# A change to a kernel

A Trainium2 kernel in raw Bass. Each change is traced through the code before it is run; then its result is given, and at the end why.

## The inputs

From the reference program:

~~~python
kernel_name = 'mk_adj_resnorm_d2_adj_r2_2effc1'
_drawn_inputs = setup_inputs
def setup_inputs(seed: int=0):
    np.random.seed(seed)
    _w = jnp.asarray
    def _rec_inputs():
        import jax
        import jax.numpy as jnp
        _gk = jax.random.key(seed)
        x = -0.000929 + 1 * jax.random.normal(jax.random.fold_in(_gk, 1), (8192, 64), jnp.float32)
        _w = (1.0 + jnp.arange(8192, dtype=jnp.float32)) ** (-0.5)
        _w = _w / _w.mean()
        _pij = jnp.clip(0.00195312 * _w[:, None] * _w[None, :], 0.0, 1.0)
        _a = jax.random.uniform(jax.random.fold_in(_gk, 2), (8192, 8192)) < _pij
        _a = jnp.logical_or(_a, jnp.eye(8192, dtype=bool))
        _af = _a.astype(jnp.float32)
        _af = _af * jax.random.uniform(jax.random.fold_in(_gk, 3), (8192, 8192), jnp.float32, 0.05, 1)
        adj = _af
        return (x, adj)
    x, adj = _rec_inputs()
    def _L0_gnn_setup():
        import jax, jax.numpy as jnp
        import numpy as np
        P_DROP = 0.1
        key = jax.random.key(seed)
        k1, k2, k3 = jax.random.split(key, 3)
        N, D = (8192, 64)
        x = jax.random.normal(k1, (N, D), dtype=jnp.float32)
        adj = jax.random.uniform(k2, (N, N), dtype=jnp.float32)
        u = jax.random.uniform(k3, (N, D), dtype=jnp.float32)
        return {'x': x, 'adj': adj, 'u': u}
    _L0_gnn_all = _L0_gnn_setup()
    _L0_gnn_in = {k: v for k, v in _L0_gnn_all.items() if k in ('u',)}
    del _L0_gnn_all
    def _L1_gnn_setup():
        import jax, jax.numpy as jnp
        import numpy as np
        N, D_IN, D_OUT = (8192, 64, 64)
        AVG_DEG = 32.0
        L2_EPS = 1e-12
        key = jax.random.key(seed)
        kx, ka, kw, kb = jax.random.split(key, 4)
        X = jax.random.normal(kx, (N, D_IN), dtype=jnp.float32)
        adj = (jax.random.uniform(ka, (N, N)) < AVG_DEG / N).astype(jnp.float32)
        bound = 1.0 / np.sqrt(2 * D_IN)
        W = jax.random.uniform(kw, (2 * D_IN, D_OUT), dtype=jnp.float32, minval=-bound, maxval=bound)
        b = jax.random.uniform(kb, (D_OUT,), dtype=jnp.float32, minval=-bound, maxval=bound)
        return {'X': X, 'adj': adj, 'W': W, 'b': b}
    _L1_gnn_all = _L1_gnn_setup()
    _L1_gnn_in = {k: v for k, v in _L1_gnn_all.items() if k in ('W', 'b')}
    del _L1_gnn_all
    return {'x': x, 'adj': adj, 'L0_gnn_u': _L0_gnn_in['u'], 'L1_gnn_W': _L1_gnn_in['W'], 'L1_gnn_b': _L1_gnn_in['b']}
def setup_inputs(seed=0):
    import zlib
    import numpy as np
    out = dict(_drawn_inputs(seed))
    spreads = {}
    factors = {'L1_gnn_b': 3.594}
    for name, (base, spread) in spreads.items():
        noise = np.random.default_rng([zlib.crc32(name.encode()), seed]).standard_normal(out[name].shape)
        drawn = base * np.exp(spread * noise) if base else spread * noise
        out[name] = jnp.asarray(drawn.astype(out[name].dtype))
    for name, factor in factors.items():
        out[name] = (out[name] * factor).astype(out[name].dtype)
    return out
~~~

## The kernel

This version passes the check below. Parts that the changes do not touch are left out, as marked.

~~~python
from collections import namedtuple
from contextlib import ExitStack
import concourse.bass as bass
from concourse import mybir
N, D, P = 8192, 64, 128
BLK = 512
TPB = BLK // P
NB = N // BLK
P_DROP = 0.1
LN_EPS = 1e-5
L2_EPS = 1e-12
SLOTS = 18
KEPT = 12
DEFER = 13
AHEAD = 8
EARLY = 1
RUN = 2
CHUNKS = 4
HEAD = 4
# ... lines 20 to 25 stand in the diff
    return i % 2
def up_halves(k, ev):
    return {"U": (0, 1, 0, 1), "L": (1 - low_half(k),) * TPB, "CU": (1,) * TPB}.get(ev[0], ())
Use = namedtuple("Use", "i j slot loads")
def keep_in_sbuf():
    def stay(i, j):
        return range(i, j + 1 if j < DEFER else NB)
    kept, live = set(), [0] * NB
    for i, j in sorted(((i, j) for i in range(NB) for j in range(i, NB)), key=lambda b: (len(stay(*b)), b)):
        if all(live[s] < KEPT for s in stay(i, j)):
            kept.add((i, j))
            for s in stay(i, j):
                live[s] += 1
    return kept
def spread(*lists):
    at = [((n - n % RUN + 0.5) / len(ls), m, x) for m, ls in enumerate(lists) for n, x in enumerate(ls)]
    return [x for _, _, x in sorted(at, key=lambda e: e[:2])]
def early_rows(k):
    return range(k + 1, k + 1 + EARLY_ROWS.get(k, 0))
def mix(one, two):
    at = [((n + 0.5) / len(ls), m, x) for m, ls in enumerate((one, two)) for n, x in enumerate(ls)]
    return [x for _, _, x in sorted(at, key=lambda e: e[:2])]
def step_events(k):
    if k == 0:
        return [("U", j) for j in range(NB)]
    kept = keep_in_sbuf()
    wide = [("U", j) for j in range(k, NB) if (k, j) not in kept]
    band = [("U", j) for j in range(k, NB) if (k, j) in kept]
# ... lines 54 to 56 left out
    if pairs and k % 2:
        pairs[0] = ("CU",) + pairs[0][1:] + ((band or wide).pop()[1],)
    free = spread(wide, low)
# ... lines 60 to 62 left out
    if early:
        return free[:HEAD] + mix(early, free[HEAD:] + hot[:1] + cold + hot[1:] + spread(band, [("L", k - 1)]))
    return head + hot[:1] + spread(rest, cold, hot[1:]) + spread(band, [("L", k - 1)])
def closing_order():
    return [NB // 2 - 2, NB // 2 - 1] + list(range(NB // 2 - 3, -1, -1))
def blocks_of(k, ev):
    if ev[0] in "UL":
        return [(k, ev[1])]
    if ev[0] == "E":
        return [(ev[1], ev[2])]
    rows = [i for i in (2 * ev[1], 2 * ev[1] + 1) if i <= ev[2]]
    return [(i, ev[2]) for i in rows] + ([(k, ev[3])] if ev[0] == "CU" else [])
def closing_groups(m):
    return [[(i, j) for i in (2 * m, 2 * m + 1) if i <= j] for j in range(max(DEFER, 2 * m), NB)]
def plan():
    kept = keep_in_sbuf()
    groups = [blocks_of(k, ev) for k in range(NB) for ev in step_events(k)]
    groups += [g for m in closing_order() for g in closing_groups(m)]
# ... lines 81 to 87 stand in the diff
            if b not in held:
                slot = min((s for s in range(SLOTS) if free_at[s] is not None and free_at[s] <= begin),
                           key=lambda s: (free_at[s], s))
                loads.append((b[0], b[1], slot, free_at[slot]))
                loads_in[slot] += 1
# ... lines 93 to 103 stand in the diff
    ACT = mybir.ActivationFunctionType
    AX = mybir.AxisListType
# ... lines 106 to 112 stand in the diff
    for k in range(NB):
        for ev in events[k]:
            n += len(blocks_of(k, ev))
            if ev[0] in ("C", "CU"):
                group_end.append(n)
            if ev[0] == "E":
                ahead_end.append(n)
            elif ev[0] != "C":
                end = n
        step_end.append(end)
    for m in order:
        n += sum(len(g) for g in closing_groups(m))
        group_end.append(n)
    with ExitStack() as ctx:
        def sb(name, shape):
            return ctx.enter_context(nc.sbuf_tensor(name, shape, fp32))
        def sem(name):
            return ctx.enter_context(nc.semaphore(name))
        adj_slots = sb("adj_slots", [P, SLOTS, TPB, BLK])
        feats = sb("feats", [P, N // P, 2 * D])
        agg2 = sb("agg2", [P, PAIRS, BLK])
        closing_operands = sb("closing_operands", [P, TPB, BLK])
        norm_scratch = sb("norm_scratch", [P, BLK])
        agg1 = sb("agg1", [P, BLK])
        stat = sb("stat", [P, 8, PT])
# ... lines 138 to 152 stand in the diff
                    for n, i in enumerate(sorted(ROWS_AHEAD))}
# ... lines 154 to 159 stand in the diff
        slot_loaded = [sem(f"slot_loaded{s}") for s in range(SLOTS)]
        xu_loaded = [sem(f"xu_loaded{c}") for c in range(CHUNKS)]
# ... lines 162 to 167 stand in the diff
        block_used = sem("block_used")
        up_out = sem("up_out")
        low_out = sem("low_out")
        ahead_out = sem("ahead_out")
        nat_done = sem("nat_done")
        nat_read = sem("nat_read")
        ln_var = sem("ln_var")
        ln_std = sem("ln_std")
        x1_ready = sem("x1_ready")
        col_out = sem("col_out")
        x1t_done = sem("x1t_done")
# ... lines 179 to 192 stand in the diff
        @block.sync
        def _(sp):
            def load_xu(c):
                part = slice(c * CT * D, (c + 1) * CT * D)
                sp.dma_start(x_stage[:, part], x[:, part]).then_inc(xu_loaded[c], 16)
                sp.dma_start(u_stage[:, part], u[:, part]).then_inc(xu_loaded[c], 16)
            load_xu(0)
            staged = True
            for n, (i, j, slot, used) in enumerate(loads):
                if staged and slot >= SLOTS - STAGE:
                    sp.wait_ge(xd_ready, 2 * CHUNKS)
                    staged = False
                if used:
                    sp.wait_ge(block_used, used)
# ... lines 207 to 237 stand in the diff
                tiles = slice(c * CT, (c + 1) * CT)
                part = slice(c * CT * D, (c + 1) * CT * D)
                act.wait_ge(masked, c + 1)
                nc.scalar.activation(feats[:, tiles, 0:D], u_stage[:, part].rearrange("p (t d) -> p t d", d=D),
                                     ACT.Copy, scale=1.0 / (1.0 - P_DROP)).then_inc(xd_ready, 1)
                nc.scalar.copy(feats[:, tiles, D:2 * D],
                               x_stage[:, part].rearrange("p (t d) -> p t d", d=D)).then_inc(xd_ready, 1)
            flushed = [0]
            begun = set()
            def keep_ahead(i):
                low = slice(low_half(i) * D, (low_half(i) + 1) * D)
                up = slice((1 - low_half(i)) * D, (2 - low_half(i)) * D)
                if i not in begun:
                    begun.add(i)
                    act.wait_ge(block_used, ahead_end[flushed[0]])
# ... lines 253 to 259 stand in the diff
                low = slice(low_half(k) * D, (low_half(k) + 1) * D)
                act.wait_ge(block_used, step_end[k])
                if k >= 1:
                    act.wait_ge(nat_done, k)
                if k in ROWS_AHEAD:
                    nc.scalar.copy(agg1[low, :], UP[k % 2][low, :]).then_inc(up_out, 1)
                else:
                    nc.scalar.copy(agg1[:, :], UP[k % 2]).then_inc(up_out, 2)
                    if k >= 1:
                        nc.scalar.copy(agg2[low, k // 2, :], LOW[k % 2]).then_inc(low_out, 1)
# ... lines 270 to 290 stand in the diff
            act.wait_ge(stored, 16 * PAIRS)
        @block.vector
        def _(dve):
            did = [0]
            def then(ins):
                did[0] += 1
                ins.then_inc(dve_did, 1)
                dve.wait_ge(dve_did, did[0])
            def wide(a, t):
                return a.unsqueeze(2).to_broadcast([P, t, D])
            def mask(c):
                part = slice(c * CT * D, (c + 1) * CT * D)
                dve.wait_ge(xu_loaded[c], 32)
                nc.vector.scalar_tensor_tensor(out=u_stage[:, part], in0=u_stage[:, part], scalar=P_DROP,
                                               in1=x_stage[:, part], op0=ALU.is_ge,
                                               op1=ALU.mult).then_inc(masked, 1)
# ... lines 307 to 321 stand in the diff
                                                    op0=ALU.mult, op1=ALU.add))
                then(nc.vector.tensor_tensor(sq, h, h, ALU.mult))
                then(nc.vector.tensor_reduce(total, sq, AX.X, ALU.add))
            def norm_rows(k):
                tiles = slice(k * TPB, (k + 1) * TPB)
                h = work
                agg = NAT.rearrange("p (t d) -> p t d", d=D)
                dve.wait_ge(nat_done, k + 1)
                dve.wait_ge(xd_ready, 2 * CHUNKS)
                if k >= 1:
                    dve.wait_ge(x1_ready, k)
                nc.vector.tensor_tensor(h, agg, feats[:, tiles, D:2 * D], ALU.add).then_inc(nat_read, 1)
                dve.wait_ge(nat_read, k + 1)
                then(nc.vector.memset(feats[:, tiles, D:D + 1], 1.0))
                centre_and_square(h, squares, stat[:, 0, 0:TPB], TPB)
                nc.vector.tensor_scalar(stat[:, 2, 0:TPB], stat[:, 0, 0:TPB], 1.0 / D, LN_EPS, ALU.mult,
                                        ALU.add).then_inc(ln_var, 1)
                dve.wait_ge(ln_std, k + 1)
                then(nc.vector.reciprocal(stat[:, 5, 0:TPB], stat[:, 3, 0:TPB]))
                then(nc.vector.tensor_tensor(lead[:, tiles], h[:, :, 0], stat[:, 5, 0:TPB], ALU.mult))
                nc.vector.tensor_tensor(feats[:, tiles, D + 1:2 * D], h[:, :, 1:D],
                                        stat[:, 5, 0:TPB].unsqueeze(2).to_broadcast([P, TPB, D - 1]),
                                        ALU.mult).then_inc(x1_ready, 1)
            def add_column(m, j):
# ... lines 346 to 348 left out
                dve.wait_ge(block_used, group_end[g])
                if row >= 1:
                    dve.wait_ge(low_out, row)
                else:
                    dve.wait_ge(consts_made, 1)
                if g:
                    dve.wait_ge(col_out, g)
                nc.vector.tensor_tensor(agg2[0:top, m, :], COL[g % 2][0:top, :], agg2[0:top, m, :],
                                        ALU.add).then_inc(col_out, 1)
# ... lines 358 to 360 left out
            def add_ahead(i):
                low = slice(low_half(i) * D, (low_half(i) + 1) * D)
                up = slice((1 - low_half(i)) * D, (2 - low_half(i)) * D)
                if i in begun:
                    dve.wait_ge(block_used, ahead_end[flushed[0]])
                    dve.wait_ge(ahead_out, 2 * flushed[0])
                    nc.vector.tensor_tensor(up_ahead[i], AHEAD_OUT[up, :], up_ahead[i],
                                            ALU.add).then_inc(ahead_out, 1)
                    nc.vector.tensor_tensor(agg2[low, i // 2, :], AHEAD_OUT[low, :], agg2[low, i // 2, :],
                                            ALU.add).then_inc(ahead_out, 1)
                begun.add(i)
                flushed[0] += 1
            def join_ahead(k):
                low = slice(low_half(k) * D, (low_half(k) + 1) * D)
                up = slice((1 - low_half(k)) * D, (2 - low_half(k)) * D)
                dve.wait_ge(block_used, step_end[k])
                dve.wait_ge(nat_done, k)
                dve.wait_ge(ahead_out, 2 * flushed[0])
                nc.vector.tensor_tensor(agg1[up, :], UP[k % 2][up, :], up_ahead[k], ALU.add).then_inc(up_out, 1)
                nc.vector.tensor_tensor(agg2[low, k // 2, :], LOW[k % 2], agg2[low, k // 2, :],
                                        ALU.add).then_inc(low_out, 1)
            mask(0)
            for k in range(NB):
                for e, ev in enumerate(events[k]):
                    if e == EARLY and k >= 1:
                        norm_rows(k - 1)
                    if ev[0] in ("C", "CU"):
                        add_column(ev[1], ev[2])
                    elif ev[0] == "E":
# ... lines 390 to 396 stand in the diff
            norm_rows(NB - 1)
# ... lines 398 to 423 stand in the diff
                nc.vector.scalar_tensor_tensor(out=rows_work, in0=wide(stat[:, 3, :], PT), scalar=-1.0 / D,
                                               in1=rows_work, op0=ALU.mult, op1=ALU.add).then_inc(centred, 1)
            def finish(q):
                dve.wait_ge(squared, q + 1)
                then(nc.vector.tensor_reduce(stat[:, 3, :], rows_squares, AX.X, ALU.add))
# ... lines 429 to 437 stand in the diff
            def close_columns(q):
                g, m = grouped[0], order[q]
                dve.wait_ge(block_used, group_end[g])
                dve.wait_ge(col_out, grouped_in_steps)
                dve.wait_ge(low_out, NB - 1)
                if q >= 2:
                    dve.wait_ge(z_done, q - 1)
                nc.vector.tensor_tensor(operands[q % 2][0:D, 0, :], COL[g % 2][0:D, :], agg2[0:D, m, :],
                                        ALU.add).then_inc(agg_ready, 1)
# ... lines 447 to 458 stand in the diff
        def _(pe):
            use = iter(uses)
            grouped = [0]
            ahead = [0]
            known = [0]
            def x1_known(j):
                if j >= known[0]:
                    known[0] = j + 1
                    pe.wait_ge(x1_ready, j + 1)
            def arrived(v):
                pe.wait_ge(slot_loaded[v.slot], 16 * v.loads)
                return adj_slots[:, v.slot]
            def up(k, v, halves, seen, todo):
                blk = arrived(v)
                if v.i == 0 and v.j % (NB // CHUNKS) == 0:
                    pe.wait_ge(xd_ready, 2 * (v.j // (NB // CHUNKS)) + 2)
                for t, h in enumerate(halves):
                    todo[h] -= 1
                    yield nc.tensor.matmul(UP[k % 2][h * D:(h + 1) * D, :], feats[:, v.j * TPB + t, 0:D],
                                           blk[:, t, :], start=not seen[h], stop=not todo[h])
# ... lines 479 to 484 stand in the diff
                                           blk[:, t, :], start=not seen[h], stop=last and t == TPB - 1)
                    seen[h] = True
            def turn_back(k):
                pe.wait_ge(up_out, 2 * (k + 1))
                if k >= 1:
                    pe.wait_ge(nat_read, k)
                else:
                    pe.wait_ge(consts_made, 1)
                for c in range(TPB):
                    for h in range(2):
                        nodes = slice(c * P + h * D, c * P + (h + 1) * D)
                        done = nc.tensor.matmul(NAT[h * D:(h + 1) * D, c * D:(c + 1) * D], agg1[:, nodes],
                                                ident_two[:, :], start=True, stop=True)
                done.then_inc(nat_done, 1)
            for k in range(NB):
                if k >= 3:
                    pe.wait_ge(low_out, k - 2)
# ... lines 502 to 507 left out
                lows, lows_todo = 0, TPB * sum(ev[0] == "L" for ev in events[k])
                for e, ev in enumerate(events[k]):
                    if e == EARLY and k >= 1:
                        turn_back(k - 1)
                    if ev[0] == "U":
                        for done in up(k, next(use), up_halves(k, ev), seen, todo):
                            pass
                        done.then_inc(block_used, 1)
                    elif ev[0] == "L":
                        v = next(use)
                        x1_known(v.j)
                        for t, _ in enumerate(up(k, v, up_halves(k, ev), seen, todo)):
                            done = nc.tensor.matmul(LOW[k % 2], feats[:, v.j * TPB + t, D:2 * D],
                                                    adj_slots[:, v.slot, t, :],
                                                    start=not lows, stop=lows == lows_todo - 1)
                            lows += 1
                        done.then_inc(block_used, 1)
                    elif ev[0] == "E":
# ... lines 526 to 531 left out
                        for t in range(TPB):
                            nc.tensor.matmul(AHEAD_OUT[(1 - low) * D:(2 - low) * D, :], feats[:, v.j * TPB + t, 0:D],
                                             blk[:, t, :], start=t == 0, stop=t == TPB - 1)
                            done = nc.tensor.matmul(AHEAD_OUT[low * D:(low + 1) * D, :],
                                                    feats[:, v.j * TPB + t, D:2 * D],
                                                    blk[:, t, :], start=t == 0, stop=t == TPB - 1)
                        done.then_inc(block_used, 1)
                        ahead[0] += 1
                    else:
                        g = grouped[0]
                        vs = [next(use) for _ in range(len(blocks_of(k, ev)))]
                        x1_known(ev[2])
                        if g >= 2:
                            pe.wait_ge(col_out, g - 1)
                        fresh = [False, False]
                        one = column(COL[g % 2], vs[0], fresh, True)
                        two = (up(k, vs[1], up_halves(k, ev), seen, todo) if ev[0] == "CU"
                               else column(COL[g % 2], vs[1], fresh, True))
                        for done_one, done in zip(one, two):
                            pass
                        done_one.then_inc(block_used, 1)
                        done.then_inc(block_used, 1)
                        grouped[0] += 1
# ... lines 555 to 591 stand in the diff
                turn_x1(q)
                g = grouped[0]
                if q >= 2:
                    pe.wait_ge(agg_ready, 2 * (q - 1))
                else:
                    pe.wait_ge(col_out, in_steps - 1 + q)
                fresh = [False, False]
                ended = 0
                for pair in closing_groups(m):
                    j = pair[0][1]
                    vs = [next(use) for _ in pair]
                    x1_known(j)
                    runs = [column(COL[g % 2], v, fresh, j == NB - 1) for v in vs]
                    for dones in zip(*runs):
# ... lines 606 to 619 stand in the diff
    import concourse.bacc as bacc
    from concourse.bass_utils import run_bass_kernel_spmd
    def by_tiles(a):
        return np.ascontiguousarray(np.asarray(a).reshape(N // P, P, D).transpose(1, 0, 2)).reshape(P, -1)
    nc = bacc.Bacc("TRN2", target_bir_lowering=False, num_devices=1)
    arrays = {
        "x": by_tiles(x),
        "adj": np.ascontiguousarray(
            np.asarray(adj).reshape(NB, BLK, NB, TPB, P).transpose(0, 2, 4, 3, 1)),
        "u": by_tiles(L0_gnn_u),
        "w": np.ascontiguousarray(L1_gnn_W),
        "b": np.ascontiguousarray(L1_gnn_b),
    }
    args = [nc.dram_tensor(f"in_{name}", a.shape, mybir.dt.float32, kind="ExternalInput").ap()
            for name, a in arrays.items()]
    out = nc.dram_tensor("out", (P, N // P * D), mybir.dt.float32, kind="ExternalOutput").ap()
    graph_layers_kernel(nc, *args, out)
    r = run_bass_kernel_spmd(nc, [{f"in_{name}": a for name, a in arrays.items()}], core_ids=[0])
    got = r.results[0]["out"]
    return np.ascontiguousarray(got.reshape(P, N // P, D).transpose(1, 0, 2)).reshape(N, D)
~~~

## The check

Each version is built for the chip and then run in the instruction-level simulator with its race detector on. The run must end, and the outputs must be finite and agree with the reference within bounds. A version can fail by a data race, a semaphore race, a deadlock, NaN or inf, wrong values, a read of memory that it has not written, or a refusal by the build. The simulator fills memory that was never written with NaN and refuses most reads of bytes that still belong to an earlier tile.

## Change 1, to the kernel above

~~~diff
--- before.py
+++ after.py
@@ -20,6 +20,8 @@
 EARLY_ROWS = {1: 8, 2: 7, 3: 4}
 STAGE = 4
 SHORT = 1
+SPREAD_BY_PE = (0, 5, 6, 7)
+W_STEP = 4
 XU_AFTER = (2, 4, 6)
 ROWS_AHEAD = {i for k in EARLY_ROWS for i in range(k + 1, k + 1 + EARLY_ROWS[k])}
 def low_half(i):
@@ -81,7 +83,7 @@
     order = [b for g in groups for b in g]
     last = {b: n for n, b in enumerate(order)}
     free_at, loads_in = [0] * SLOTS, [0] * SLOTS
-    held, uses, loads = {}, [], []
+    held, uses, loads, diag = {}, [], [], []
     for group in groups:
         begin = len(uses)
         for b in group:
@@ -93,11 +95,13 @@
                 free_at[slot] = None
                 held[b] = slot
             slot = held[b]
+            if b[0] == b[1] and len(diag) == b[0]:
+                diag.append((slot, len(uses) + 1))
             uses.append(Use(b[0], b[1], slot, loads_in[slot]))
         for n, b in enumerate(group):
             if begin + n == last[b] or b not in kept:
                 free_at[held.pop(b)] = begin + n + 1
-    return uses, loads
+    return uses, loads, diag
 def graph_layers_kernel(nc: bass.Bass, x: bass.AP, adj: bass.AP, u: bass.AP, w: bass.AP, b: bass.AP, out: bass.AP):
     fp32 = mybir.dt.float32
     ALU = mybir.AluOpType
@@ -106,7 +110,7 @@
     PAIRS = NB // 2
     PT = 2 * TPB
     CT = N // P // CHUNKS
-    uses, loads = plan()
+    uses, loads, diag = plan()
     events = [step_events(k) for k in range(NB)]
     order = closing_order()
     step_end, group_end, ahead_end, n = [], [], [], 0
@@ -138,15 +142,17 @@
         lead = sb("lead", [P, N // P])
         ident = sb("ident", [P, P])
         ident_two = sb("ident_two", [P, D])
-        w_par = sb("w_par", [P, 2, 2 * D + 1])
+        w_par = sb("w_par", [P, 2, D + 1])
+        pick = sb("pick", [P, 2, D])
         w_lead = sb("w_lead", [P, 2, D])
         psum = ctx.enter_context(nc.psum_tensor("psum", [P, 8, BLK], fp32))
         UP = [psum[:, 0, :], psum[:, 2, :]]
         LOW = [psum[h * D:(h + 1) * D, 1 + 2 * h, :] for h in range(2)]
         COL = [psum[:, 4, :], psum[:, 5, :]]
         NAT = psum[:, 6, 0:TPB * D]
-        DEG = psum[:, 6, TPB * D:TPB * D + PT]
-        X1T = psum[:, 7, :]
+        X1T = [psum[:, 7, :], psum[:, 1, :]]
+        Z_BANKS = [(0, 3), (2, 6)]
+        DEG = [psum[:, 0, :], psum[:, 2, :]]
         AHEAD_OUT = psum[:, 7, :]
         operands = [closing_operands[:, 0:2, :], closing_operands[:, 2:4, :]]
         up_ahead = {i: closing_operands[(1 - low_half(i)) * D:(2 - low_half(i)) * D, n // 2, :]
@@ -154,6 +160,7 @@
         work, squares = (norm_scratch[:, n * TPB * D:(n + 1) * TPB * D].rearrange("p (t d) -> p t d", d=D)
                          for n in range(2))
         rows_work, rows_squares = (feats[:, n * PT:(n + 1) * PT, 0:D] for n in range(2))
+        spread_deg = [norm_scratch, agg1]
         results = [agg2[:, m, :].rearrange("p (t d) -> p t d", d=D) for m in range(PAIRS)]
         x_stage = adj_slots[:, SLOTS - STAGE:SLOTS - STAGE // 2].rearrange("p s t n -> p (s t n)")
         u_stage = adj_slots[:, SLOTS - STAGE // 2:].rearrange("p s t n -> p (s t n)")
@@ -162,6 +169,9 @@
         w_loaded = sem("w_loaded")
         w_shifted = sem("w_shifted")
         bias_loaded = sem("bias_loaded")
+        diag_ready = sem("diag_ready")
+        deg_sent = sem("deg_sent")
+        deg_out = sem("deg_out")
         masked = sem("masked")
         xd_ready = sem("xd_ready")
         consts_made = sem("consts_made")
@@ -179,14 +189,16 @@
         x1t_out = sem("x1t_out")
         z_done = sem("z_done")
         z_read = sem("z_read")
-        deg_read = sem("deg_read")
         agg_ready = sem("agg_ready")
+        positive = sem("positive")
         sq_ready = sem("sq_ready")
         norm_ready = sem("norm_ready")
         centred = sem("centred")
         squared = sem("squared")
         result_ready = sem("result_ready")
         stored = sem("stored")
+        scaled = sem("scaled")
+        own_copied = sem("own_copied")
         made = sem("made")
         dve_did = sem("dve_did")
         block = ctx.enter_context(nc.Block())
@@ -207,31 +219,23 @@
                 sp.dma_start(adj_slots[:, slot], adj[i, j]).then_inc(slot_loaded[slot], 16)
                 if n in XU_AFTER:
                     load_xu(1 + XU_AFTER.index(n))
-                if n == 8:
-                    for par in range(2):
-                        own, agg = (1 - par) * D, par * D
-                        sp.wait_ge(consts_made, 1)
-                        sp.dma_start(w_par[agg:agg + D, par, 0:D], w[D:2 * D, :]).then_inc(w_loaded, 16)
-                        sp.dma_start(w_par[own:own + D, par, 0:D], w[D:2 * D, :]).then_inc(w_loaded, 16)
-                        sp.dma_start(w_par[own:own + D, par, D:2 * D], w[0:D, :]).then_inc(w_loaded, 16)
-                    sp.dma_start(w_lead[:, 0, :], w[D, :].partition_broadcast(P)).then_inc(w_loaded, 16)
-                    sp.dma_start(w_lead[:, 1, :], w[0, :].partition_broadcast(P)).then_inc(w_loaded, 16)
-                if n == 8 + NB:
-                    sp.wait_ge(w_shifted, 5)
-                    for par in range(2):
-                        own = (1 - par) * D
-                        sp.dma_start(w_par[own:own + 1, par, D:2 * D], b.unsqueeze(0)).then_inc(bias_loaded, 16)
         @block.gpsimd
         def _(pool):
             nc.gpsimd.memset(ident[:, :], 0.0).then_inc(made, 1)
             nc.gpsimd.memset(w_par[:, :, :], 0.0).then_inc(made, 1)
             nc.gpsimd.memset(agg2[0:D, 0, :], 0.0).then_inc(made, 1)
-            pool.wait_ge(made, 3)
+            nc.gpsimd.memset(pick[:, :, :], 0.0).then_inc(made, 1)
+            pool.wait_ge(made, 4)
             nc.gpsimd.affine_select(out=ident[:, :], in_=ident[:, :], compare_op=ALU.not_equal, fill=1.0,
                                     base=0, pattern=[[-1, P]], channel_multiplier=1).then_inc(made, 1)
-            pool.wait_ge(made, 4)
+            pool.wait_ge(made, 5)
             nc.gpsimd.tensor_tensor(ident_two[:, :], ident[:, 0:D], ident[:, D:2 * D],
                                     ALU.add).then_inc(consts_made, 1)
+            for slot, used in diag:
+                pool.wait_ge(block_used, used)
+                for t in range(TPB):
+                    square = adj_slots[:, slot, t, t * P:(t + 1) * P]
+                    nc.gpsimd.tensor_tensor(square, square, ident[:, :], ALU.add).then_inc(diag_ready, 1)
         @block.scalar
         def _(act):
             for c in range(CHUNKS):
@@ -253,7 +257,25 @@
                     nc.scalar.copy(up_ahead[i], AHEAD_OUT[up, :]).then_inc(ahead_out, 1)
                     nc.scalar.copy(agg2[low, i // 2, :], AHEAD_OUT[low, :]).then_inc(ahead_out, 1)
                 flushed[0] += 1
+            def load_weights():
+                act.wait_ge(consts_made, 1)
+                for par in range(2):
+                    agg = slice(par * D, (par + 1) * D)
+                    own = slice((1 - par) * D, (2 - par) * D)
+                    act.dma_start(w_par[agg, par, 0:D], w[D:2 * D, :]).then_inc(w_loaded, 16)
+                    act.dma_start(w_lead[agg, par, :], w[D, :].partition_broadcast(D)).then_inc(w_loaded, 16)
+                    act.dma_start(w_par[own, par, 0:D], w[0:D, :]).then_inc(w_loaded, 16)
+                    act.dma_start(w_lead[own, par, :], w[0, :].partition_broadcast(D)).then_inc(w_loaded, 16)
+            def load_bias():
+                act.wait_ge(w_shifted, 1)
+                for par in range(2):
+                    own = (1 - par) * D
+                    act.dma_start(w_par[own:own + 1, par, 0:D], b.unsqueeze(0)).then_inc(bias_loaded, 16)
             for k in range(NB):
+                if k == W_STEP:
+                    load_weights()
+                if k == W_STEP + 4:
+                    load_bias()
                 for ev in events[k]:
                     if ev[0] == "E":
                         keep_ahead(ev[1])
@@ -270,21 +292,48 @@
                 act.wait_ge(ln_var, k + 1)
                 nc.scalar.activation(stat[:, 3, 0:TPB], stat[:, 2, 0:TPB], ACT.Sqrt).then_inc(ln_std, 1)
             def finish(q):
+                first, second = Z_BANKS[q % 2]
+                z = psum[:, first:second + 1:second - first, 0:TPB * (D + 1)].rearrange("p r (c w) -> p r c w", w=D + 1)
+                act.wait_ge(z_done, q + 1)
+                nc.scalar.activation(rows_work.rearrange("p (r c) d -> p r c d", c=TPB), z[:, :, :, 0:D],
+                                     ACT.Relu).then_inc(positive, 1)
                 act.wait_ge(sq_ready, 2 * q + 1)
                 nc.scalar.activation(stat[:, 1, :], stat[:, 0, :], ACT.Sqrt).then_inc(norm_ready, 1)
                 act.wait_ge(centred, q + 1)
                 nc.scalar.activation(rows_squares, rows_work, ACT.Square).then_inc(squared, 1)
                 act.wait_ge(sq_ready, 2 * q + 2)
                 nc.scalar.activation(stat[:, 5, :], stat[:, 4, :], ACT.Sqrt).then_inc(norm_ready, 1)
-                act.wait_ge(result_ready, q + 1)
+                if q < PAIRS - 1:
+                    act.wait_ge(result_ready, q + 1)
+                    for t in range(PT):
+                        nc.scalar.activation(results[order[q]][:, t, :], rows_work[:, t, :], ACT.Copy,
+                                             scale=stat[:, 6, t:t + 1]).then_inc(scaled, 1)
+                    act.wait_ge(scaled, PT * (q + 1))
+                else:
+                    act.wait_ge(result_ready, q + 1)
                 act.dma_start(out[:, order[q] * PT * D:(order[q] + 1) * PT * D],
                               agg2[:, order[q], :]).then_inc(stored, 16)
-            for q, m in enumerate(order):
+            def send_degree(q):
+                act.wait_ge(agg_ready, 2 * q + 2)
+                if q >= 2:
+                    act.wait_ge(x1t_out, 2 * (q - 1))
+                for par in range(2):
+                    agg = par * D
+                    own = slice((1 - par) * D, (2 - par) * D)
+                    act.dma_start(spread_deg[q % 2][own, :],
+                                  operands[q % 2][agg:agg + 1, par, :].unsqueeze(1).to_broadcast([1, D, BLK])).then_inc(deg_sent, 16)
+            def copy_own(q):
                 act.wait_ge(x1t_done, q + 1)
                 if q >= 2:
                     act.wait_ge(z_done, q - 1)
-                nc.scalar.copy(operands[q % 2][D:2 * D, 0, :], X1T[D:2 * D, :]).then_inc(x1t_out, 1)
-                nc.scalar.copy(operands[q % 2][0:D, 1, :], X1T[0:D, :]).then_inc(x1t_out, 1)
+                for par in range(2):
+                    own = slice((1 - par) * D, (2 - par) * D)
+                    nc.scalar.copy(operands[q % 2][own, par, :], X1T[q % 2][own, :]).then_inc(own_copied, 1)
+            for q in range(PAIRS):
+                if q not in SPREAD_BY_PE:
+                    send_degree(q)
+                else:
+                    copy_own(q)
                 if q >= 1:
                     finish(q - 1)
             finish(PAIRS - 1)
@@ -307,15 +356,13 @@
             grouped = [0]
             def shift_weights():
                 dve.wait_ge(consts_made, 1)
-                for half in range(2):
-                    nc.vector.memset(w_par[half * D:half * D + 1, :, 2 * D:], 1.0).then_inc(w_shifted, 1)
+                for par in range(2):
+                    agg, own = par * D, (1 - par) * D
+                    then(nc.vector.memset(w_par[own:own + 1, par, D:], 1.0))
+                    then(nc.vector.memset(pick[agg:agg + 1, par, :], 1.0))
                 dve.wait_ge(w_loaded, 8 * 16)
-                lead2 = w_lead[:, 0, :].unsqueeze(1).to_broadcast([P, 2, D])
-                nc.vector.tensor_tensor(w_par[:, :, 0:D], w_par[:, :, 0:D], lead2, ALU.subtract).then_inc(w_shifted, 1)
-                for par in range(2):
-                    own = slice((1 - par) * D, (2 - par) * D)
-                    nc.vector.tensor_tensor(w_par[own, par, D:2 * D], w_par[own, par, D:2 * D], w_lead[own, 1, :],
-                                            ALU.subtract).then_inc(w_shifted, 1)
+                nc.vector.tensor_tensor(w_par[:, :, 0:D], w_par[:, :, 0:D], w_lead[:, :, :],
+                                        ALU.subtract).then_inc(w_shifted, 1)
             def centre_and_square(h, sq, total, t):
                 then(nc.vector.tensor_reduce(total, h, AX.X, ALU.add))
                 then(nc.vector.scalar_tensor_tensor(out=h, in0=wide(total, t), scalar=-1.0 / D, in1=h,
@@ -390,7 +437,7 @@
                         add_ahead(ev[1])
                     if k == 0 and e in XU_AFTER:
                         mask(1 + XU_AFTER.index(e))
-                if k == 0:
+                if k == W_STEP + 2:
                     shift_weights()
                 if k in ROWS_AHEAD:
                     join_ahead(k)
@@ -398,26 +445,21 @@
             def normalise(q):
                 m = order[q]
                 tiles = slice(m * PT, (m + 1) * PT)
-                z = psum[:, 2 * (q % 2):2 * (q % 2) + 2, :].rearrange("p r (c w) -> p (r c) w", w=2 * D)
+                first, second = Z_BANKS[q % 2]
+                z = psum[:, first:second + 1:second - first, 0:TPB * (D + 1)].rearrange("p r (c w) -> p r c w", w=D + 1)
                 own = feats[:, tiles, D + 1:2 * D]
+                floor = stat[:, 7, :].rearrange("p (r c) -> p r c", c=TPB)
                 dve.wait_ge(z_done, q + 1)
-                if q >= 1:
-                    dve.wait_ge(result_ready, q)
-                nc.vector.tensor_scalar(stat[:, 7, :], DEG, 1.0, None, ALU.max).then_inc(deg_read, 1)
-                dve.wait_ge(deg_read, q + 1)
-                then(nc.vector.reciprocal(stat[:, 7, :], stat[:, 7, :]))
-                then(nc.vector.tensor_tensor(rows_work, z[:, :, 0:D], wide(stat[:, 7, :], PT), ALU.mult))
-                nc.vector.tensor_tensor(rows_work, z[:, :, D:2 * D], rows_work, ALU.add).then_inc(z_read, 1)
+                nc.vector.tensor_scalar(floor, z[:, :, :, D], L2_EPS, None, ALU.mult).then_inc(z_read, 1)
+                dve.wait_ge(positive, q + 1)
+                then(nc.vector.tensor_tensor(rows_squares, rows_work, rows_work, ALU.mult))
+                then(nc.vector.tensor_reduce(stat[:, 0, :], rows_squares, AX.X, ALU.add))
                 dve.wait_ge(z_read, q + 1)
-                then(nc.vector.scalar_tensor_tensor(out=rows_squares, in0=rows_work, scalar=0.0,
-                                                    in1=rows_work, op0=ALU.max, op1=ALU.mult))
-                then(nc.vector.tensor_reduce(stat[:, 0, :], rows_squares, AX.X, ALU.add))
-                nc.vector.tensor_scalar(stat[:, 0, :], stat[:, 0, :], L2_EPS * L2_EPS, None,
-                                        ALU.max).then_inc(sq_ready, 1)
+                then(nc.vector.tensor_tensor(stat[:, 7, :], stat[:, 7, :], stat[:, 7, :], ALU.mult))
+                nc.vector.tensor_tensor(stat[:, 0, :], stat[:, 0, :], stat[:, 7, :], ALU.max).then_inc(sq_ready, 1)
                 dve.wait_ge(norm_ready, 2 * q + 1)
                 then(nc.vector.reciprocal(stat[:, 2, :], stat[:, 1, :]))
-                then(nc.vector.scalar_tensor_tensor(out=rows_work, in0=rows_work, scalar=0.0,
-                                                    in1=wide(stat[:, 2, :], PT), op0=ALU.max, op1=ALU.mult))
+                then(nc.vector.tensor_tensor(rows_work, rows_work, wide(stat[:, 2, :], PT), ALU.mult))
                 then(nc.vector.tensor_tensor(rows_work[:, :, 0], rows_work[:, :, 0], lead[:, tiles], ALU.add))
                 then(nc.vector.tensor_tensor(rows_work[:, :, 1:D], rows_work[:, :, 1:D], own, ALU.add))
                 then(nc.vector.tensor_reduce(stat[:, 3, :], rows_work, AX.X, ALU.add))
@@ -429,9 +471,12 @@
                 nc.vector.tensor_scalar(stat[:, 4, :], stat[:, 3, :], 1.0 / D, LN_EPS, ALU.mult,
                                         ALU.add).then_inc(sq_ready, 1)
                 dve.wait_ge(norm_ready, 2 * q + 2)
-                then(nc.vector.reciprocal(stat[:, 6, :], stat[:, 5, :]))
-                nc.vector.tensor_tensor(results[order[q]], rows_work, wide(stat[:, 6, :], PT),
-                                        ALU.mult).then_inc(result_ready, 1)
+                if q < PAIRS - 1:
+                    nc.vector.reciprocal(stat[:, 6, :], stat[:, 5, :]).then_inc(result_ready, 1)
+                else:
+                    then(nc.vector.reciprocal(stat[:, 6, :], stat[:, 5, :]))
+                    nc.vector.tensor_tensor(results[order[q]], rows_work, wide(stat[:, 6, :], PT),
+                                            ALU.mult).then_inc(result_ready, 1)
             grouped_in_steps = grouped[0]
             dve.wait_ge(x1_ready, NB)
             dve.wait_ge(block_used, step_end[-1])
@@ -447,12 +492,34 @@
                 nc.vector.tensor_tensor(operands[q % 2][D:2 * D, 1, :], COL[g % 2][D:2 * D, :],
                                         agg2[D:2 * D, m, :], ALU.add).then_inc(agg_ready, 1)
                 grouped[0] += 1
+            def scale_own(q):
+                dve.wait_ge(x1t_done, q + 1)
+                if q in SPREAD_BY_PE:
+                    dve.wait_ge(deg_out, 1 + SPREAD_BY_PE.index(q))
+                    dve.wait_ge(own_copied, 2 + 2 * SPREAD_BY_PE.index(q))
+                    deg, x1t = DEG[q % 2], [operands[q % 2][(1 - par) * D:(2 - par) * D, par, :] for par in range(2)]
+                else:
+                    dve.wait_ge(deg_sent, 32 * sum(p not in SPREAD_BY_PE for p in range(q + 1)))
+                    deg, x1t = spread_deg[q % 2], [X1T[q % 2][(1 - par) * D:(2 - par) * D, :] for par in range(2)]
+                for par in range(2):
+                    own = slice((1 - par) * D, (2 - par) * D)
+                    nc.vector.scalar_tensor_tensor(out=operands[q % 2][own, par, :], in0=deg[own, :], scalar=1.0,
+                                                   in1=x1t[par], op0=ALU.max,
+                                                   op1=ALU.mult).then_inc(x1t_out, 1)
             for q in range(PAIRS):
-                if q >= 1:
+                if q - 1 in SPREAD_BY_PE and q - 1 > 0:
                     normalise(q - 1)
-                close_columns(q)
-                if q >= 1:
+                    close_columns(q)
                     finish(q - 1)
+                    scale_own(q)
+                elif q >= 1:
+                    close_columns(q)
+                    normalise(q - 1)
+                    scale_own(q)
+                    finish(q - 1)
+                else:
+                    close_columns(q)
+                    scale_own(q)
             normalise(PAIRS - 1)
             finish(PAIRS - 1)
         @block.tensor
@@ -479,6 +546,8 @@
                     seen[h] = True
             def column(bank, v, seen, last):
                 blk = arrived(v)
+                if v.i == v.j:
+                    pe.wait_ge(diag_ready, TPB * (v.i + 1))
                 h = v.i % 2
                 for t in range(TPB):
                     yield nc.tensor.matmul(bank[h * D:(h + 1) * D, :], feats[:, v.j * TPB + t, D:2 * D],
@@ -555,37 +624,47 @@
             def turn_x1(q):
                 m = order[q]
                 x1_known(2 * m + 1)
-                if q >= 1:
-                    pe.wait_ge(x1t_out, 2 * q)
+                if q == 1:
+                    pe.wait_ge(low_out, NB - 1)
+                elif q >= 2:
+                    pe.wait_ge(x1t_out, 2 * (q - 1))
                 for c in range(TPB):
                     for par in range(2):
                         half = (1 - par) * D
-                        done = nc.tensor.matmul(X1T[half:half + D, c * P:(c + 1) * P],
+                        done = nc.tensor.matmul(X1T[q % 2][half:half + D, c * P:(c + 1) * P],
                                                 feats[:, (2 * m + par) * TPB + c, D:2 * D], ident[:, :],
                                                 start=True, stop=True)
                 done.then_inc(x1t_done, 1)
+            def spread_degree(q):
+                pe.wait_ge(agg_ready, 2 * q + 2)
+                pe.wait_ge(own_copied, 2 + 2 * SPREAD_BY_PE.index(q))
+                if q >= 2:
+                    pe.wait_ge(z_read, 2 * (q - 1))
+                    pe.wait_ge(positive, q - 1)
+                for par in range(2):
+                    own = slice((1 - par) * D, (2 - par) * D)
+                    done = nc.tensor.matmul(DEG[q % 2][own, :], pick[:, par, :], operands[q % 2][:, par, :],
+                                            start=True, stop=True)
+                done.then_inc(deg_out, 1)
             def times_w(q):
                 pe.wait_ge(agg_ready, 2 * q + 2)
                 pe.wait_ge(x1t_out, 2 * q + 2)
-                if q >= 2:
-                    pe.wait_ge(z_read, q - 1)
-                if q >= 1:
-                    pe.wait_ge(deg_read, q)
-                else:
+                if q == 1:
                     pe.wait_ge(nat_read, NB)
+                elif q >= 2:
+                    pe.wait_ge(z_read, 2 * (q - 1))
+                    pe.wait_ge(positive, q - 1)
                 for par in range(2):
                     for c in range(TPB):
                         for h in range(2):
                             nodes = slice(c * P + h * D, c * P + (h + 1) * D)
-                            nc.tensor.matmul(psum[h * D:(h + 1) * D, 2 * (q % 2) + par, c * P:(c + 1) * P],
-                                                    operands[q % 2][:, par, nodes],
-                                                    w_par[:, par, 0:2 * D], start=True, stop=True)
-                            done = nc.tensor.matmul(DEG[h * D:(h + 1) * D, par * TPB + c:par * TPB + c + 1],
-                                                    operands[q % 2][:, par, nodes],
-                                                    w_par[:, par, 2 * D:], start=True, stop=True)
+                            done = nc.tensor.matmul(psum[h * D:(h + 1) * D, Z_BANKS[q % 2][par],
+                                                         c * (D + 1):(c + 1) * (D + 1)],
+                                                    operands[q % 2][:, par, nodes], w_par[:, par, :],
+                                                    start=True, stop=True)
                 done.then_inc(z_done, 1)
             pe.wait_ge(ahead_out, 2 * ahead[0])
-            pe.wait_ge(w_shifted, 5)
+            pe.wait_ge(w_shifted, 1)
             pe.wait_ge(bias_loaded, 2 * 16)
             in_steps = grouped[0]
             for q, m in enumerate(order):
@@ -606,14 +685,18 @@
                         pass
                     for done in dones:
                         done.then_inc(block_used, 1)
-                    due = 1 if q == SHORT else 2
-                    if ended < due <= ended + len(pair):
-                        if q == 0:
-                            turn_back(NB - 1)
-                        else:
+                    ended += 1
+                    if q == 0 and ended == 1:
+                        turn_back(NB - 1)
+                    if q - 1 in SPREAD_BY_PE:
+                        if ended == 1:
+                            spread_degree(q - 1)
+                        elif ended == 2:
                             times_w(q - 1)
-                    ended += len(pair)
+                if q >= 1 and q - 1 not in SPREAD_BY_PE:
+                    times_w(q - 1)
                 grouped[0] += 1
+            spread_degree(PAIRS - 1)
             times_w(PAIRS - 1)
 def kernel(x, adj, L0_gnn_u, L1_gnn_W, L1_gnn_b):
     import numpy as np
~~~

### Trace

1. The diff in order.
   - Constants: `SPREAD_BY_PE = (0, 5, 6, 7)` and `W_STEP = 4` are new.
   - `plan`: returns `diag`, the slot and use count of the first use of each block (i, i).
   - Buffers: `w_par` becomes [P, 2, 65] and `pick` [P, 2, 64] is new. X1T is banks 7 and 1, Z is (0, 3) and (2, 6), DEG is banks 0 and 2. `spread_deg` aliases `norm_scratch` and `agg1`.
   - Semaphores: `diag_ready`, `deg_sent`, `deg_out`, `positive`, `scaled` and `own_copied` come; `deg_read` goes.
   - SP: the weight loads leave. Pool: one more memset, and the identity added to the diagonal blocks.
   - ACT: weight and bias loads, `send_degree`, `copy_own`, relu, and scaling of the results.
   - DVE: `shift_weights`, `normalise`, `finish`, `scale_own` and a new loop order.
   - PE: the diagonal wait, `spread_degree`, a new `times_w`, and its placement.

2. Constants on Pool. Four memsets raise `made` to 4, `affine_select` raises it to 5, and `ident_two` waits for 5. The last two are gated by `pool.wait_ge(made, 4)` and `(made, 5)`, so `ident` and the zero fill of `pick` are complete once `consts_made` is 1.

3. Diagonal add. Does the identity land on the right elements? The host layout gives slot[p, t, n] = adj[i·512+n, j·512+t·128+p], so the diagonal has n = t·128+p, which is `adj_slots[:, slot, t, t * P:(t + 1) * P]`. Pool waits `block_used >= used`, which follows the U use of (i, i). `column` waits `diag_ready >= TPB * (v.i + 1)`: 4 for i=0, 32 for i=7, 64 for i=15. A diagonal block has a stay of one to three steps and sorts early in `keep_in_sbuf`, so it is kept and its slot is held until its last use. The later reload waits on `block_used`, behind the column that waited for Pool. This is ordered.

4. Does the identity change the function? The old code put `w[D:2 * D]` on the own rows too, and 1.0 at both partitions 0 and 64 of the degree column, so its aggregate and degree already contained the node itself. The new add replaces that. The own rows, scaled by max(deg, 1), carry deg in row 0, which scales the bias and fills column 64 of z. A common factor deg cancels in the norm, and the floor becomes L2_EPS·deg. The algebra agrees.

5. Weights. ACT issues 4 DMAs per parity, 8 in all, so `w_loaded` reaches 128, which equals `dve.wait_ge(w_loaded, 8 * 16)`. Each half of `w_lead` is written for both parities. `w_shifted` gets 1 increment; ACT waits for 1 at k=8, after DVE reached it at k=6. PE then waits `bias_loaded` for 32. The counts match.

6. X1T banks. q=0 writes bank 7 after `ahead_out`. q=1 writes bank 1 after `low_out >= 15`, so LOW[0] has been read. q=2 waits `x1t_out >= 2`, which is `scale_own(0)`. For q=3 the value is 4, and for q=7 it is 12. Each scale adds 2, and the PE reaches q only after the producers of q-2 can run.

7. Degree spread. For q=0, ACT's `copy_own(0)` gives `own_copied` 2, DVE's `close_columns(0)` gives `agg_ready` 2, and PE at q=1, `ended == 1`, runs `spread_degree(0)` into bank 0. DVE scales with one PSUM input and one SBUF input, which is legal. For q=1, two DMAs give `deg_sent` 32 and the wait is 32·1. For q=2 it is 64; for q=4, 128. `send_degree(q)` needs `agg_ready` from `close_columns(q)`, which DVE issues after the wait of `scale_own(q-1)`, so rounds do not mix in `deg_sent`. The DMA source has shape [1, 64, 512] against a [64, 512] destination, with equal element counts; the Trainium skill does not say whether the builder takes the differing shapes.

8. Z banks. `times_w(0)` writes banks 0 and 3: DEG[0] was read before `x1t_out` reached 2, and LOW[1] before `low_out` reached 15. `times_w(1)` writes 2 and 6 after `nat_read >= 16`. Columns end at 4·65 = 260, inside the 512 of a bank.

9. Reuse of the Z banks: does the count of `z_read` match? The writer of the semaphore in `normalise` is one line: `nc.vector.tensor_scalar(floor, z[:, :, :, D], ...).then_inc(z_read, 1)`. The old increment, on the second `tensor_tensor`, is removed. So `z_read` is 1 after `normalise(0)` and q+1 after `normalise(q)`, as DVE's own `dve.wait_ge(z_read, q + 1)` assumes. The ACT relu, the other reader of z, increments `positive`, not `z_read`. PE however waits `pe.wait_ge(z_read, 2 * (q - 1))` in `times_w` and `spread_degree`, where the old wait in `times_w` was `q - 1`.

10. The values by hand.
    - `times_w(2)`, at the end of PE's q=3 trip: needs `z_read >= 2` and `positive >= 1`. `normalise(0)` and `normalise(1)` give 2; `normalise(1)` needs `z_done` 2, posted by `times_w(1)` at the end of q=2. It passes.
    - `times_w(3)`, at the end of q=4: needs `z_read >= 4`. The fourth increment is in `normalise(3)`, which begins with `dve.wait_ge(z_done, q + 1)`, that is 4. `z_done` becomes 4 only at the end of `times_w(3)` itself, since each `times_w` posts one.

11. Could another instruction supply the missing increment? DVE's `finish`, `close_columns` and `scale_own` increment `sq_ready`, `result_ready`, `agg_ready` and `x1t_out`. ACT's lines hold no `z_read`. The omitted lines of `add_column` belong to the steps of the passing version, whose waits of `q + 1` on DVE and `q - 1` on PE leave room for one increment per `normalise`. With `z_read` at 3, PE stops before the matmuls of `times_w(3)`.

12. The other engines at that point. DVE at q=4 runs `close_columns(4)`, then `normalise(3)`, and stops at `z_done >= 4` with 3 present. ACT runs `send_degree(4)`, then `finish(3)`, which also waits `z_done >= 4`. PE waits for DVE and DVE for PE, on every schedule.

13. Remaining places. In `finish` on ACT, for q < 7, `scaled` is awaited at 8·(q+1) before the store, matching 8 activations per q. `own_copied` values 2, 4, 6, 8 match q = 0, 5, 6, 7. Neither adds an earlier failure.

14. Weighing. The cycle of step 10 is certain and needs no timing. The DMA shape of step 7 is only an open point about the builder. The forecast is that the run stops with PE at `z_read >= 4` and DVE at `z_done >= 4`: a deadlock.

Verdict before the run: it deadlocks (chance of passing: 3 in 100).

### Result

The version failed with a data race.

~~~text
PsumBankConflict: PSUM bank conflict (core 0): Activation READ(psum) and the earlier DVE READ(psum) both use PSUM bank 0, partitions 0-31, and nothing orders them: the earlier instruction is DVE instruction #263 and engine Activation is only synchronized with DVE instructions through #262.
Prior Instruction I-1774 : DVE TensorScalarPtr wait:S[z_done]>=1 out=[dt.float32@stat_set+56:[[64, 128], [1, 8]]] in=[dt.float32@psum_set+64:[[4096, 128], [1536, 2], [65, 4]], 0.000000000001] op0=AluOpType.mult reverse0=False op1=AluOpType.bypass reverse1=False apply_transpose=False is_tensor_scalar_addr=False is_scalar_tensor_tensor=False is_tensor_tensor_scan=False negate_second_output=False  update:S[z_read]++1
Current Instruction I-938 : ACT Activation wait:S[z_done]>=1 out=[dt.float32@feats_set:[[8192, 128], [128, 8], [1, 64]]] in=[dt.float32@psum_set:[[4096, 128], [1536, 2], [65, 4], [1, 64]], 0, 1, 0] func=ActivationFunctionType.Relu  update:S[positive]++1
~~~

## Trying a fix

In the message, DVE instruction #263 is the `floor` read in `normalise(0)`, and the Activation is the relu in `finish(0)` on ACT. Both wait only for `z_done` 1, and both read Z banks 0 and 3. The change added the relu as a second reader, ordered against DVE by nothing until `positive`, which DVE awaits after its read. One engine must wait for the other. DVE already posts `z_read` q + 1 after `floor`, so the relu can await that, which also implies `z_done`.

A second fault lies behind it, as steps 9 to 12 found: `normalise` posts one `z_read`, while `times_w` and `spread_degree` ask for 2 * (q - 1), so `times_w(3)` asks for 4 with 3 present. Both waits need q - 1.

~~~diff
--- before.py
+++ after.py
@@ -295,5 +295,5 @@
                 first, second = Z_BANKS[q % 2]
                 z = psum[:, first:second + 1:second - first, 0:TPB * (D + 1)].rearrange("p r (c w) -> p r c w", w=D + 1)
-                act.wait_ge(z_done, q + 1)
+                act.wait_ge(z_read, q + 1)
                 nc.scalar.activation(rows_work.rearrange("p (r c) d -> p r c d", c=TPB), z[:, :, :, 0:D],
                                      ACT.Relu).then_inc(positive, 1)
@@ -640,5 +640,5 @@
                 pe.wait_ge(own_copied, 2 + 2 * SPREAD_BY_PE.index(q))
                 if q >= 2:
-                    pe.wait_ge(z_read, 2 * (q - 1))
+                    pe.wait_ge(z_read, q - 1)
                     pe.wait_ge(positive, q - 1)
                 for par in range(2):
@@ -653,5 +653,5 @@
                     pe.wait_ge(nat_read, NB)
                 elif q >= 2:
-                    pe.wait_ge(z_read, 2 * (q - 1))
+                    pe.wait_ge(z_read, q - 1)
                     pe.wait_ge(positive, q - 1)
                 for par in range(2):
~~~

The relu now follows the `floor` read of the same q in both banks. No cycle arises: `floor` needs only `z_done`, and DVE waits for `positive` after it. With q - 1, `times_w(3)` needs `z_read` 2, from `normalise(1)`, the last reader of banks 2 and 6. Waits traced through q = 7 can all be met. The risk left is a later fault in the closing rounds that the early stop hid, or one in left-out lines. Chance of passing: 85 in 100.

The patched version passed the check.

The run confirms that the three hunks together pass the check; no chip ran them, and none was tested alone, so the `z_read` deadlock stays derived from the code. The patch cures the conflict and gives up the overlap of Relu and `floor` read. Waiting for `positive` before that read would also order them. The forecast's "the last reader of banks 2 and 6" is false: the Relu of `finish(1)` reads them later, covered by the PE wait on `positive`.

## Why change 1 failed

The deciding rule is that two engines may not access one PSUM bank and quadrant unordered, even when both only read and their columns are disjoint. The Trainium skill on PSUM bank collisions states it. Before the change only DVE read z, so no pair of readers existed.

The rule for the second fault is that a wait can pass only if increments enough to meet it do not themselves depend on what follows that wait.

A chip would be harmed if the reads overlap: the skill reports `PSUM_COLLISION`, status 1004 and mostly wrong data for ScalarE-read with VectorE-read, including at disjoint columns.

The trace in hindsight. Step 9 went wrong by omission. It named the Relu as "the other reader of z", but checked only what each reader increments, as if two reads needed no order. Step 8 treated the Z banks only for reuse by PE, never for two readers at once.

The deadlock of steps 9 to 12 recounts correctly. It was not reached, because the conflict at q = 0 is met first, and the patched version lowers both waits, so no run showed it alone. Step 14 ranked it first because the earlier pair was never examined.

To carry over. When a change gives a second engine a read of a PSUM result, check that a semaphore orders the two readers against each other per bank and quadrant. A shared wait on the producer does not do this, and disjoint columns do not help.
